# A change to a kernel

A Trainium2 kernel in raw Bass for eight cores. Each change is traced through the code before it is run; then its result is given, and at the end why.

## The inputs

The reference program's inputs, by name, type and shape, before any split over the cores:

~~~text
L0_attn_x: float32 [8, 256, 256]
L0_attn_wq: float32 [256, 2048]
L0_attn_wk: float32 [256, 2048]
L0_attn_wv: float32 [256, 2048]
L0_attn_conv_q: float32 [4, 2048]
L0_attn_conv_k: float32 [4, 2048]
L0_attn_conv_v: float32 [4, 2048]
L0_attn_wfa: float32 [256, 128]
L0_attn_wfb: float32 [128, 16]
L0_attn_wb: float32 [256, 16]
L0_attn_wga: float32 [256, 128]
L0_attn_wgb: float32 [128, 2048]
L0_attn_a_log: float32 [16]
L0_attn_dt_bias: float32 [16]
L0_attn_o_norm_w: float32 [128]
L0_attn_wo: float32 [2048, 256]
L0_attn_ln1_w: float32 [256]
L0_attn_ln2_w: float32 [256]
L0_attn_w_gate: float32 [256, 1024]
L0_attn_w_up: float32 [256, 1024]
L0_attn_w_down: float32 [1024, 256]
L0_ffn_router_w: float32 [256, 8]
L0_ffn_Wa: float32 [8, 256, 128]
L0_ffn_Wb: float32 [8, 128, 256]
~~~

## The kernel

This version passes the check below. Parts that the changes do not touch are left out, as marked.

~~~python
from contextlib import ExitStack
import concourse.bass as bass
from concourse import mybir
F32 = mybir.dt.float32
F32R = mybir.dt.float32r
U32 = mybir.dt.uint32
ALU = mybir.AluOpType
ACT = mybir.ActivationFunctionType
AX = mybir.AxisListType
LOG_EXP = "natural_log_exp_and_others"
SILU = "silu_and_others"
CORES = 8
P = 128
T, D = 256, 256
KT = D // P
TT_ = T // P
H, DH = 16, 128
TAPS = 4
NE, RANK = 8, 128
PAIRS = NE // 2
LOW, INNER = 128, 1024
NM = INNER // P
GM = 3
PER = 2
UNITS = H // PER
CH = PER * TT_
N = CH * P
WSLOTS = 4
OSLOTS = 2
SUB = 32
SUBS = P // SUB
BATCH = 2
# ... lines 33 to 40 stand in the diff
BLOCKS = BATCH * CH * SUBS
SETS = P // BLOCKS
WIDE = SUB // SETS
YSLOTS = 4
EPS = 1e-6
LN_EPS = 1e-5
FAR = -30720.0
def wait(eng, sem, value):
    if value > 0:
        eng.wait_ge(sem, value)
def spread(ap, shape, axis=2):
    return ap.unsqueeze(axis).to_broadcast(shape)
class Semaphores:
    def __init__(self, nc, ctx):
        self.nc, self.all = nc, {}
        ctx.callback(self.release)
    def __call__(self, name):
        if name not in self.all:
            self.all[name] = self.nc.alloc_semaphore(name=name)
        return self.all[name]
    def release(self):
        self.nc.clear_and_free_semaphores(list(self.all.values()))
        self.nc.all_engine_barrier()
class Tiles:
    pass
class Steps:
    def __init__(self, sem):
        self.sem, self.count = sem, 0
    def next(self):
        self.count += 1
        return self.sem, 1
    def wait(self, eng):
        eng.wait_ge(self.sem, self.count)
def three_products(nc, out, left, right, halves, first=True, last=True, right_low=None, **more):
    passes = [(a, b, k) for a, b in ((0, 0), (1, 0), (0, 1)) for k in range(halves)]
    for i, (a, b, k) in enumerate(passes):
        if right_low and (b, k) == (1, 0):
            nc.tensor.wait_ge(*right_low)
        done = nc.tensor.matmul(out, left(a, k), right(b, k), start=(first and i == 0),
                                stop=(last and i == len(passes) - 1), **more)
    return done
def by_chunk(x):
    return x.rearrange("p (c i) -> p c i", c=CH)
def half(ap, second):
    return ap.rearrange("p (b c) i -> p b c i", c=TT_)[:, :, second, :]
def by_tile(bank):
    return bank[:].rearrange("p (t d) -> p t d", t=TT_)
def allocate(nc, ctx):
    def sb(name, shape, dt=F32):
        place[name] = -(-nc.sbuf_base // 32) * 32
        return ctx.enter_context(nc.sbuf_tensor(name, shape, dt))
    def rounded(name, room, at, shape):
        return nc.alloc_sbuf_tensor_at(name, shape, F32R, offset=place[room] + 4 * at)[:]
    place = {}
    g = Tiles()
    g.f_stats = sb("f_stats", [P, TT_, 6])
    g.f_mv = sb("f_mv", [P, TT_, 2])
    g.a_stats = sb("a_stats", [P, TT_, 6])
    g.a_mv = sb("a_mv", [P, TT_, 2])
    g.lnv = sb("lnv", [P, TT_])
# ... lines 101 to 137 left out
    g.q2sum = sb("u_q2sum", [P, UNITS * CH])
# ... lines 139 to 150 left out
    g.after = sb("after", [P, P])
# ... lines 152 to 177 left out
    g.taps = sb("conv_taps", [P, 3 * TAPS, H])
# ... lines 179 to 194 left out
    g.gm = [by_chunk(room[:, i * N:(i + 1) * N]) for i in range(GM)]
# ... lines 196 to 199 left out
    g.Pt = sb("Pt", [P, UNITS, CH, P])
    g.Lt = sb("Lt", [P, UNITS, CH, P])
    g.Kd = sb("Kd", [P, UNITS, PER, DH])
# ... lines 203 to 212 left out
    g.Vn = [by_chunk(x[:]) for x in g.hc]
    g.U = [by_chunk(x[:]) for x in g.conv[0:2]]
    g.St = sb("St", [P, PER, DH])
    g.QS = sb("QS", [P, CH, DH])
    g.O = by_chunk(g.conv[2][:])
    g.OG = g.xnT[:].rearrange("p k t -> p (k t)")
    g.og_parts = [rounded("og_hi", "experts_or_gates", 0, [P, UNITS, N]), rounded("og_lo", "Pt", 0, [P, UNITS, N])]
# ... lines 220 to 229 left out
    g.up_parts = [rounded("up_hi", "Lt", 0, [P, KT, INNER]), rounded("up_lo", low, size, [P, KT, INNER])]
    g.down_parts = [rounded("down_hi", "Lt", size, [P, NM, D]), rounded("down_lo", low, 2 * size, [P, NM, D])]
# ... lines 232 to 238 left out
    g.bank = [ctx.enter_context(nc.psum_tensor(f"bank{i}", [P, N], F32)) for i in range(8)]
# ... lines 240 to 272 left out
def norm_vector(nc, dve, g, S, n, x):
    stats_vector(nc, dve, g, S, n, x, "f", g.f_stats, g.f_mv)
    dve.wait_ge(S("rstd"), n + 1)
    for t in range(TT_):
        nc.vector.tensor_scalar(g.xn[:, t, :], x[:, t, :], g.f_mv[:, t, 0:1], g.rstd[:, t:t + 1], ALU.subtract,
                                ALU.mult).then_inc(S("xn"), 1)
    nc.vector.tensor_tensor(g.q1[:], g.f_mv[:, :, 1], g.rstd[:], ALU.mult).then_inc(*g.v.next())
    g.v.wait(dve)
    nc.vector.tensor_tensor(g.q2[:], g.q1[:], g.rstd[:], ALU.mult).then_inc(*g.v.next())
    g.v.wait(dve)
    nc.vector.tensor_scalar(g.q3[:], g.q2[:], float(D), 1e-24, ALU.mult, ALU.max).then_inc(S("q3"), 1)
def router_vector(nc, dve, g, S, n):
# ... lines 285 to 300 left out
    nc.vector.tensor_tensor(g.diff2[:], g.diff[:], spread(g.rn[:, :], [P, TT_, NE]), ALU.mult
# ... lines 302 to 314 left out
    nc.vector.tensor_tensor(g.chosen[:], g.ex[:], g.hits[:], ALU.mult).then_inc(*g.v.next())
# ... lines 316 to 320 left out
    nc.vector.scalar_tensor_tensor(out=g.comb[:], in0=g.chosen[:], scalar=0.5,
                                   in1=spread(g.rtotal[:, :], [P, TT_, NE]), op0=ALU.mult, op1=ALU.mult
                                   ).then_inc(*g.v.next())
    g.v.wait(dve)
def weigh(nc, dve, g, S, n, e, x, out):
    dve.wait_ge(S("down"), n * NE + e + 1)
    for t in range(TT_):
        if e > 0:
            dve.wait_ge(S("weighed"), (n * NE + e - 1) * TT_ + t + 1)
        nc.vector.scalar_tensor_tensor(
            out=out[:, t, :], in0=down_bank(g, n, e)[:, t * D:(t + 1) * D], scalar=g.comb[:, t, e:e + 1],
            in1=(x if e == 0 else out)[:, t, :], op0=ALU.mult, op1=ALU.add).then_inc(S("weighed"), 1)
# ... lines 333 to 350 left out
def taps_vector(nc, dve, g, S):
    dve.wait_ge(S("conv_T"), 1)
    for c in range(3):
        last = nc.vector.tensor_copy(g.taps[:, c * TAPS:(c + 1) * TAPS, :],
# ... lines 355 to 402 left out
def first_tensor(nc, pe, g, S):
# ... lines 404 to 409 left out
    warm(nc, g, 2)
# ... lines 411 to 420 left out
    def down(p):
        pe.wait_ge(S(f"first_down_in{2 * p}"), 16)
        pe.wait_ge(S("hc"), p + 1)
        for i in range(2):
# ... lines 425 to 430 left out
            last.then_inc(S("down"), 1)
# ... lines 432 to 434 left out
    for p in range(PAIRS):
        if p + 2 < PAIRS:
            up(p + 2)
        down(p)
        if p == 1:
            taps_tensor(nc, pe, g, S)
def second_tensor(nc, pe, g, S):
# ... lines 442 to 447 left out
    warm(nc, g, 7)
# ... lines 449 to 459 left out
    def down(p):
# ... lines 461 to 463 left out
        for i in range(2):
# ... lines 465 to 470 left out
            last.then_inc(S("down"), 1)
# ... lines 472 to 475 left out
    for p in range(PAIRS):
        if p + 2 < PAIRS:
            up(p + 2)
        down(p)
# ... lines 480 to 491 left out
def gates_vector(nc, dve, g, S):
# ... lines 493 to 502 left out
    for t in range(TT_):
        nc.vector.tensor_scalar(g.xn[:, t, :], g.x1[:, t, :], g.a_mv[:, t, 0:1], g.both[:, t:t + 1],
                                ALU.subtract, ALU.mult).then_inc(S("hid"), 1)
    dve.wait_ge(S("rstd2"), 1)
    for t in range(TT_):
        nc.vector.tensor_scalar(g.res[:, t, :], g.x1[:, t, :], g.a_mv[:, t, 0:1], g.rstd2[:, t:t + 1],
                                ALU.subtract, ALU.mult)
# ... lines 510 to 515 left out
    nc.vector.tensor_scalar(g.zb[:], g.bank[4][:, TT_ * H:2 * TT_ * H].rearrange("p (t h) -> p t h", t=TT_), -1.0, 80.0,
                            ALU.mult, ALU.min).then_inc(S("zb"), 1)
# ... lines 518 to 522 left out
    nc.vector.scalar_tensor_tensor(out=g.decay[:].rearrange("p h t -> p t h"), in0=g.softplus[:], scalar=-1.0,
                                   in1=spread(g.ea[:, :], [P, TT_, H], 1), op0=ALU.mult, op1=ALU.mult
                                   ).then_inc(S("g"), 1)
def beta_vector(nc, dve, g, S):
# ... lines 527 to 531 left out
    nc.vector.tensor_scalar(g.neg_eg[:], g.eg[:], -1.0, None, ALU.mult)
# ... lines 533 to 557 left out
def warm(nc, g, products, bank=7):
    for _ in range(products):
        nc.tensor.matmul(g.bank[bank][:, 0:P], g.ident[:], g.ident[:], start=True, stop=True)
# ... lines 561 to 566 left out
def gates_tensor(nc, pe, g, S):
    pe.wait_ge(S("taps_T"), 1)
    warm(nc, g, 18)
# ... lines 570 to 575 left out
    warm(nc, g, 4)
    pe.wait_ge(S("hT"), 1)
    pe.wait_ge(S("small_in"), SMALL_LOADS * 16)
    for w, bank in ((g.wfa, 6), (g.wga, 5)):
# ... lines 580 to 596 left out
def decay_matrix(nc, pe, g, S, u):
# ... lines 598 to 601 left out
    wait(pe, S("Pt"), u - 1)
    bank = g.bank[6 + u % 2]
# ... lines 604 to 611 left out
def turn_inverses(nc, pe, g, S, u):
    pe.wait_ge(S(f"flat_in{u % YSLOTS}"), (u // YSLOTS + 1) * 16)
    wait(pe, S("R1"), u - 1)
    nc.tensor.transpose(turned_bank(g, u)[:, 0:P], g.flat[u % YSLOTS][:].rearrange("p s x -> p (s x)"), g.ident[:]
                        ).then_inc(S("YT"), 1)
def merge_pairs(nc, pe, g, S, a):
    pe.wait_ge(S("TT"), a + 1)
    for c in range(CH):
        for q in (0, 2):
            last = nc.tensor.matmul(g.bank[1][sub(q + 1), c * SUB:(c + 1) * SUB], g.Lt[sub(q), a, c, sub(q + 1)],
                                    g.TT[sub(q), c, sub(0)], start=True, stop=True,
                                    tile_position=(q * SUB, (q + 1) * SUB))
    last.then_inc(S("F"), 1)
def turn_values(nc, pe, g, S, a):
    wait(pe, S("Vn"), a)
    for j in range(CH):
        last = nc.tensor.transpose(g.bank[0][:, j * P:(j + 1) * P], g.vT[:, a, j * P:(j + 1) * P], g.ident[:])
    last.then_inc(S("VT"), 1)
def finish_pairs(nc, pe, g, S, a):
    Y, bM = g.Y[a % YSLOTS], g.bank[1]
    pe.wait_ge(S(f"y_in{a % YSLOTS}"), (a // YSLOTS + 1) * 16 * SUBS)
    pe.wait_ge(S("F1"), a + 1)
    for c in range(CH):
        for q in (0, 2):
            nc.tensor.matmul(bM[sub(q), c * SUB:(c + 1) * SUB], g.F1[sub(q + 1), c, :], Y[sub(q + 1), c, sub(q + 1)],
                             start=True, stop=True, tile_position=((q + 1) * SUB, q * SUB))
        last = nc.tensor.matmul(bM[sub(1), (CH + c) * SUB:(CH + c + 1) * SUB], Y[sub(1), c, sub(1)],
                                g.F1[sub(1), c, :], start=True, stop=True, tile_position=(SUB, SUB))
    last.then_inc(S("X"), 1)
def merge_halves(nc, pe, g, S, a):
    pe.wait_ge(S("merged"), a + 1)
    for c in range(CH):
        last = nc.tensor.matmul(g.bank[1][LOW_HALF, c * 2 * SUB:(c + 1) * 2 * SUB], g.Lt[UP, a, c, LOW_HALF],
                                g.TT[UP, c, :], start=True, stop=True, tile_position=(0, 2 * SUB))
    last.then_inc(S("F'"), 1)
def finish_halves(nc, pe, g, S, a):
    pe.wait_ge(S("F2"), a + 1)
    for c in range(CH):
        last = nc.tensor.matmul(g.bank[1][UP, c * 2 * SUB:(c + 1) * 2 * SUB], g.F2[LOW_HALF, c, :],
                                g.Y[a % YSLOTS][LOW_HALF, c, LOW_HALF], start=True, stop=True,
                                tile_position=(2 * SUB, 0))
    last.then_inc(S("X'"), 1)
def copy_inverses(nc, act, g, S, u):
    act.wait_ge(S("YT"), u + 1)
    wait(act, S("F'"), u)
    act.wait_ge(S("blank"), 1)
    turned = turned_bank(g, u)[:, 0:P].rearrange("p (c i) -> p c i", c=CH)
    nc.scalar.activation(g.TT[sub(1), :, sub(1)], turned[sub(1)], ACT.Copy)
    nc.scalar.activation(g.TT[:, :, sub(0)], turned, ACT.Copy).then_inc(S("TT"), 1)
def copy_pairs(nc, act, g, S, a):
    act.wait_ge(S("F"), a + 1)
    for q in (1, 3):
        last = nc.scalar.activation(g.F1[sub(q)], g.bank[1][sub(q), 0:CH * SUB].rearrange("p (c i) -> p c i", c=CH),
                                    ACT.Copy)
    last.then_inc(S("F1"), 1)
def copy_merged(nc, act, g, S, a):
    act.wait_ge(S("X"), a + 1)
    nc.scalar.activation(g.TT[sub(1), :, sub(0)],
                         g.bank[1][sub(1), CH * SUB:2 * CH * SUB].rearrange("p (c i) -> p c i", c=CH),
                         ACT.Copy, scale=-1.0)
    for q in (2, 0):
        last = nc.scalar.activation(g.Y[a % YSLOTS][sub(q), :, sub(q + 1)],
                                    g.bank[1][sub(q), 0:CH * SUB].rearrange("p (c i) -> p c i", c=CH), ACT.Copy,
                                    scale=-1.0)
        if q == 2:
            last.then_inc(S("merged"), 1)
def copy_lower_half(nc, act, g, S, a):
    act.wait_ge(S("F'"), a + 1)
    nc.scalar.activation(g.F2[LOW_HALF], g.bank[1][LOW_HALF, 0:CH * 2 * SUB].rearrange("p (c i) -> p c i", c=CH),
                         ACT.Copy).then_inc(S("F2"), 1)
def copy_halves(nc, act, g, S, a):
    act.wait_ge(S("X'"), a + 1)
    nc.scalar.activation(g.Y[a % YSLOTS][UP, :, LOW_HALF],
                         g.bank[1][UP, 0:CH * 2 * SUB].rearrange("p (c i) -> p c i", c=CH), ACT.Copy, scale=-1.0
                         ).then_inc(S("Y"), 1)
def cols(u):
    return slice(u * CH, (u + 1) * CH)
# ... lines 689 to 694 stand in the diff
        if step == 0:
            dve.wait_ge(S("tap"), 3 * u + c + 1)
        else:
            dve.wait_ge(S("taps"), taps_done(u, c, step))
        for hh in range(PER):
            at = hh * T
            out = g.conv[c][:, at + s:at + T]
            last = nc.vector.scalar_tensor_tensor(
                out=out, in0=g.bank[c][:, at:at + T - s],
                scalar=g.taps[:, c * TAPS + TAPS - 1 - s, u * PER + hh:u * PER + hh + 1], in1=out, op0=ALU.mult,
                op1=ALU.add)
        last.then_inc(S("taps"), 1)
    def norm_sums(u):
        dve.wait_ge(S("k2"), u + 1)
        nc.vector.tensor_scalar(g.ssq[:, cols(u)], g.k2[:, cols(u)], EPS, None, ALU.add).then_inc(S("ssq"), 1)
    def norm_inverse(u):
        dve.wait_ge(S("ssq"), u + 1)
        nc.vector.reciprocal(g.rk[:, cols(u)], g.ssq[:, cols(u)]).then_inc(*g.v.next())
    def norm_beta(u):
        g.v.wait(dve)
        nc.vector.tensor_tensor(g.cs[:, cols(u)], g.rk[:, cols(u)],
                                g.beta[:].rearrange("p h t -> p (h t)")[:, cols(u)], ALU.mult).then_inc(*g.v.next())
    def lower(u):
        dve.wait_ge(S("KK"), u + 1)
        g.v.wait(dve)
        dve.wait_ge(S("Pt"), u + 1)
        for j in range(CH):
            last = nc.vector.scalar_tensor_tensor(
# ... lines 723 to 733 stand in the diff
        if u == 2:
            beta_vector(nc, dve, g, S)
    for r in range(1, UNITS + 1):
        front, u = r < UNITS, r - 1
        if front:
            tap(r, 0, 0)
        norm_sums(u)
        if front:
            tap(r, 0, 1)
        norm_inverse(u)
        if front:
            tap(r, 0, 2)
        norm_beta(u)
        if front:
            tap(r, 1, 0)
        lower(u)
# ... lines 750 to 757 stand in the diff
                dve.wait_ge(S("taps"), taps_done(r, 2))
                nc.vector.tensor_tensor(g.conv[2][:], g.conv[2][:], g.second[:], ALU.add).then_inc(S("v_sum"), 1)
def front_scalar(nc, act, g, S):
    def tap(u, c):
        act.wait_ge(S("qkv"), 3 * u + c + 1)
        wait(act, S("qkv_silu"), 3 * (u - 1) + c + 1)
        for s, room in ((0, g.conv[c]), (1, g.second))[:TAPS - VECTOR_TAPS[c]]:
            if s:
                act.wait_ge(S("second_blank"), 1)
                wait(act, S("v_sum"), u)
            for hh in range(PER):
                at = hh * T
                last = nc.scalar.activation(room[:, at + s:at + T], g.bank[c][:, at:at + T - s], ACT.Copy,
                                            scale=g.taps[:, c * TAPS + TAPS - 1 - s, u * PER + hh:u * PER + hh + 1])
        last.then_inc(S("tap"), 1)
    def silu(u, c):
        if c < 2:
            act.wait_ge(S("taps"), taps_done(u, c))
        else:
            act.wait_ge(S("v_sum"), u + 1)
        nc.scalar.activation((g.qT, g.kT, g.vT)[c][:, u, :], g.conv[c][:], ACT.Silu).then_inc(S("qkv_silu"), 1)
    def squares(u, bank, ready, room, sums, done):
        act.wait_ge(S(ready), u + 1)
        for j in range(CH):
            last = nc.scalar.activation(room[:, j, :], bank[:, j * P:(j + 1) * P], ACT.Square,
                                        accum_out=sums[:, u * CH + j:u * CH + j + 1])
        last.then_inc(S(done), 1)
    def keys(u):
        act.wait_ge(S("Pt"), u + 1)
        for i in range(PER):
            j = i * TT_
            last = nc.scalar.activation(g.Kd[:, u, i, :], g.bank[3][:, j * P:(j + 1) * P], ACT.Copy,
                                        scale=g.Pt[:, u, j, P - 1:P])
        last.then_inc(S("Kd"), 1)
    def decays(u):
        act.wait_ge(S("D"), u + 1)
        nc.scalar.activation(g.Pt[:, u], by_chunk(g.bank[6 + u % 2][:]), ACT.Exp).then_inc(S("Pt"), 1)
    def square_room(u):
        return by_chunk(g.gT[:, u, :]) if u < UNITS - 1 else by_chunk(g.conv[2][:])
    def gate(u):
        act.wait_ge(S("gate"), u + 1)
        wait(act, S("q2s"), u + (u < UNITS - 1))
        nc.scalar.activation(g.gT[:, u, :], g.bank[7][:], ACT.Silu).then_inc(S("gT"), 1)
    act.wait_ge(S("taps_T"), 1)
    tap(0, 0)
    gate_functions(nc, act, g, S)
    tap(0, 1)
    act.wait_ge(S("sums"), 1)
    nc.scalar.activation(g.eg[:], g.bank[4][:, P:P + H * TT_], ACT.Exp).then_inc(S("eg"), 1)
    tap(0, 2)
    for u in range(UNITS):
        decays(u)
    nc.scalar.preload_act_table_set(SILU)
    act.wait_ge(S("down"), NE)
    for c in range(2):
        silu(0, c)
    for r in range(1, UNITS + 1):
# ... lines 815 to 843 stand in the diff
        wait(pe, S("taps"), taps_done(u - 1, c))
        for hh in range(PER):
            for k in range(KT):
                last = nc.tensor.matmul(g.bank[c][:, hh * T:(hh + 1) * T],
                                        g.wqkv[:, u % WSLOTS, c, k, hh * DH:(hh + 1) * DH], g.hT[:, k, :],
                                        start=(k == 0), stop=(k == KT - 1))
        last.then_inc(S("qkv"), 1)
    def turn(u, bank, x, name):
        for j in range(CH):
            last = nc.tensor.transpose(bank[:, j * P:(j + 1) * P], x[:, u, j * P:(j + 1) * P], g.ident[:])
        last.then_inc(S(name), 1)
    def products(u, bank, x, name):
        for j in range(CH):
            at = slice(j * P, (j + 1) * P)
            last = nc.tensor.matmul(bank[:, at], g.kT[:, u, at], x[:, u, at], start=True, stop=True)
        last.then_inc(S(name), 1)
    def gate(u):
        wait(pe, S("gT"), u)
        for hh in range(PER):
            last = nc.tensor.matmul(g.bank[7][:, hh * T:(hh + 1) * T], g.wgb[:, u % WSLOTS, hh * DH:(hh + 1) * DH],
                                    g.gateT[:], start=True, stop=True)
        last.then_inc(S("gate"), 1)
    project(0, 0)
    gate_products(nc, pe, g, S)
    project(0, 1)
    decay_sums(nc, pe, g, S)
    project(0, 2)
    for u in range(UNITS):
        decay_matrix(nc, pe, g, S, u)
    for r in range(1, UNITS + 1):
        front, u = r < UNITS, r - 1
        if front:
            project(r, 0)
        if r == 1:
            project(r, 1)
# ... lines 879 to 893 stand in the diff
        if u == 0:
# ... lines 895 to 918 stand in the diff
    return 2 * sum(SHARE[:z + 1])
def pool_steps(z):
    return 2 * sum(SUB - 1 - x for x in SHARE[:z + 1])
def invert(eng, ops, own, outer, g, S, z, j):
    Lb, Y = g.Lb[lb_slot(z)], g.Yb[:, z]
    if j == 0:
        eng.wait_ge(S(f"lb_in{lb_slot(z)}"), (z // 3 + 1) * 16 * SETS)
    elif j == SHARE[z]:
        eng.wait_ge(S("vector_inv"), vector_steps(z))
    width = j // SETS + 1
    shape = [P, width, SUB - 1 - j]
    terms = outer[:, 0:shape[1] * shape[2]].rearrange("b (x i) -> b x i", x=width)
    wait(eng, own.sem, own.count)
    ops.tensor_tensor(terms, spread(Lb[:, j, j + 1:], shape, 1), spread(Y[:, 0:width, j], shape), ALU.mult
                      ).then_inc(*own.next())
    own.wait(eng)
    ops.tensor_tensor(Y[:, 0:width, j + 1:], Y[:, 0:width, j + 1:], terms, ALU.subtract).then_inc(*own.next())
SPLIT_UNITS = UNITS - 2
def back_vector(nc, dve, g, S):
    turns = [(z, j) for z in range(BATCHES) for j in range(SHARE[z])]
    steps = Steps(S("vector_inv"))
    def some_steps(r, part):
        if r < len(ROUND_STEPS):
            for _ in range(min(ROUND_STEPS[r][part], len(turns))):
                invert(dve, nc.vector, steps, g.outer[1], g, S, *turns.pop(0))
    def add_projected(p, hh):
        dve.wait_ge(S("proj"), p * PER + hh + 1)
        dve.wait_ge(S("fo"), p + 1)
        wait(dve, S("added"), p * PER + hh)
        for t in range(TT_):
            j = hh * TT_ + t
            last = nc.vector.scalar_tensor_tensor(
                out=g.res[:, t, :], in0=g.bank[6 + hh][:, t * D:(t + 1) * D],
                scalar=g.fo[:, p * CH + j:p * CH + j + 1], in1=g.res[:, t, :], op0=ALU.mult, op1=ALU.add)
            if t == TT_ - 1 or (p, hh) == (UNITS - 1, PER - 1):
                last.then_inc(S("added"), 1)
    for r in range(UNITS + 3):
        a, b, o, p = r, r - 1, r - 2, r - 3
        if 0 <= b < UNITS:
            dve.wait_ge(S("W0"), b + 1)
            wait(dve, S("Om"), b - 1)
            nc.vector.tensor_tensor(half(g.U[b % 2], 0), half(by_chunk(g.bank[2][:]), 0),
                                    spread(g.cs[:, cols(b)].rearrange("p (b c) -> p b c", c=TT_)[:, :, 0],
                                           [P, PER, DH]), ALU.mult).then_inc(S("U0"), 1)
        if p >= UNITS - 2:
            add_projected(p, 0)
        some_steps(r, 0)
        if a < UNITS:
            dve.wait_ge(S("VT"), a + 1)
            dve.wait_ge(S("nk"), 1)
            wait(dve, S("W1"), a - 1)
            nc.vector.tensor_tensor(g.Vn[a % 2], by_chunk(g.bank[0][:]),
                                    spread(g.nk[:, cols(a)], [P, CH, DH]), ALU.mult).then_inc(S("Vn"), 1)
        some_steps(r, 1)
        if 0 <= o < UNITS:
            dve.wait_ge(S("OT"), o + 1)
            dve.wait_ge(S("gT"), o + 1)
            if o == UNITS - 1:
                dve.wait_ge(S("proj"), o * PER)
            nc.vector.scalar_tensor_tensor(out=g.bank[5][:] if o < SPLIT_UNITS else g.OG, in0=g.bank[5][:],
                                           scalar=g.onorm[:, 0:1], in1=g.gT[:, o, :], op0=ALU.mult, op1=ALU.mult
                                           ).then_inc(S("OG"), 1)
        if 0 <= p < UNITS - 2:
            add_projected(p, 0)
        if 0 <= b < UNITS:
            dve.wait_ge(S("KS"), b + 1)
            for j in (1, 3):
                last = nc.vector.scalar_tensor_tensor(
                    out=g.Vn[b % 2][:, j, :], in0=g.bank[3][:, j * DH:(j + 1) * DH],
                    scalar=g.neg_eg[:, b * CH + j:b * CH + j + 1], in1=g.Vn[b % 2][:, j, :], op0=ALU.mult, op1=ALU.add)
            last.then_inc(S("R1"), 1)
        if 0 <= o < SPLIT_UNITS:
            dve.wait_ge(S("split_high"), 2 * o + 1)
            nc.vector.tensor_tensor(g.og_parts[1][:, o, :], g.bank[5][:], g.og_parts[0][:, o, :].bitcast(F32), ALU.subtract
                                    ).then_inc(S("split_low"), 1)
        if 0 <= b < UNITS:
            dve.wait_ge(S("W1"), b + 1)
            nc.vector.tensor_tensor(half(g.U[b % 2], 1), half(by_chunk(g.bank[2][:]), 1),
                                    spread(g.cs[:, cols(b)].rearrange("p (b c) -> p b c", c=TT_)[:, :, 1],
                                           [P, PER, DH]), ALU.mult).then_inc(S("U1"), 1)
        if 0 <= o < UNITS:
            dve.wait_ge(S("so"), o + 1)
            dve.wait_ge(S("cq"), 1)
            nc.vector.scalar_tensor_tensor(out=g.eo[:, cols(o)], in0=g.so[:, cols(o)], scalar=1.0 / DH,
# ... lines 1003 to 1009 stand in the diff
        if 0 <= o < SPLIT_UNITS:
            dve.wait_ge(S("split_high"), 2 * o + 2)
            nc.vector.tensor_tensor(g.wo_lo[:, o % OSLOTS], g.wo[:, o % OSLOTS], g.wo_hi[:, o].bitcast(F32), ALU.subtract
                                    ).then_inc(S("split_low"), 1)
        if 0 <= b < UNITS:
            dve.wait_ge(S("Om"), b + 1)
            dve.wait_ge(S("QSo"), b + 1)
            wait(dve, S("OT"), b)
            wait(dve, S("so"), b)
# ... lines 1019 to 1025 stand in the diff
    nc.scalar.activation(g.nk[:], g.lnk[:], ACT.Exp, scale=0.5).then_inc(S("nk"), 1)
def back_scalar(nc, act, g, S):
    for r in range(1, UNITS + 2):
        a, b, o = r, r - 1, r - 2
        if a < UNITS:
            copy_pairs(nc, act, g, S, a)
        if a < UNITS:
            copy_merged(nc, act, g, S, a)
        if 0 <= b < UNITS:
            act.wait_ge(S("S"), b + 1)
            nc.scalar.activation(g.St[:], half(by_chunk(g.bank[2][:]), 1), ACT.Copy).then_inc(S("St"), 1)
        if a < UNITS:
            copy_lower_half(nc, act, g, S, a)
        if 0 <= o < SPLIT_UNITS:
            act.wait_ge(S("OG"), o + 1)
            nc.scalar.activation(g.og_parts[0][:, o, :], g.bank[5][:], ACT.Copy).then_inc(S("split_high"), 1)
        if 0 <= o < UNITS:
            act.wait_ge(S("O"), o + 1)
            for j in range(CH):
                last = nc.scalar.activation(g.vT[:, o, j * P:(j + 1) * P], g.O[:, j, :], ACT.Square,
                                            accum_out=g.so[:, o * CH + j:o * CH + j + 1])
            last.then_inc(S("so"), 1)
        if 0 <= b < UNITS:
            act.wait_ge(S("QSm"), b + 1)
            wait(act, S("O"), b)
            act.wait_ge(S("QS_blank"), 1)
            for j in (1, 3):
                last = nc.scalar.activation(g.QS[:, j, :], g.bank[4][:, j * DH:(j + 1) * DH], ACT.Copy,
                                            scale=g.eg[:, b * CH + j:b * CH + j + 1])
            last.then_inc(S("QSo"), 1)
        if a < UNITS:
            copy_halves(nc, act, g, S, a)
        if 0 <= o < SPLIT_UNITS:
            act.wait_ge(S(f"wo_in{o % OSLOTS}"), (o // OSLOTS + 1) * 16)
            nc.scalar.activation(g.wo_hi[:, o], g.wo[:, o % OSLOTS], ACT.Copy).then_inc(S("split_high"), 1)
        if a + 1 < UNITS:
            copy_inverses(nc, act, g, S, a + 1)
        if 0 <= o < UNITS:
            act.wait_ge(S("eo"), o + 1)
            nc.scalar.activation(g.lno[:, cols(o)], g.eo[:, cols(o)], ACT.Ln).then_inc(*g.a.next())
            g.a.wait(act)
            nc.scalar.activation(g.fo[:, cols(o)], g.lno[:, cols(o)], ACT.Exp, scale=-0.5).then_inc(S("fo"), 1)
def back_tensor(nc, pe, g, S):
    bW, bS, bO = g.bank[2], g.bank[3], g.bank[4]
    def project(o, hh, tiles=range(TT_)):
        pe.wait_ge(S(f"wo_in{o % OSLOTS}"), (o // OSLOTS + 1) * 16)
        pe.wait_ge(S("OG"), o + 1)
        wait(pe, S("added"), (o - 1) * PER + hh + 1 if o else 0)
        if o == 0:
            pe.wait_ge(S("gT"), UNITS)
            pe.wait_ge(S("QK"), UNITS)
        if o < SPLIT_UNITS:
            pe.wait_ge(S("split_low"), 2 * o + 2)
        for t in tiles:
            j = hh * TT_ + t
            out = g.bank[6 + hh][:, t * D:(t + 1) * D]
            if o < SPLIT_UNITS:
                last = three_products(nc, out, lambda part, k: g.og_parts[part][:, o, j * P:(j + 1) * P],
                                      lambda part, k: (g.wo_hi[:, o], g.wo_lo[:, o % OSLOTS])[part][:, hh, :], 1)
            else:
# ... lines 1086 to 1089 left out
    def turn_next(a):
        turn_values(nc, pe, g, S, a)
        turn_inverses(nc, pe, g, S, a)
    pe.wait_ge(S("Kd"), UNITS)
    turn_next(1)
    for r in range(1, UNITS + 2):
# ... lines 1096 to 1101 left out
            wait(pe, S("U1"), b)
            for j in (0, 2):
                last = nc.tensor.matmul(bW[:, j * DH:(j + 1) * DH], Yb[:, j, :], Vn[:, j, :], start=True, stop=True)
            last.then_inc(S("W0"), 1)
        if merge:
            merge_pairs(nc, pe, g, S, a)
        if write:
            project(p, 0)
        elif merge:
            warm(nc, g, 3)
        if read:
            pe.wait_ge(S("O"), o + 1)
            wait(pe, S("OG"), o)
            for j in range(CH):
                last = nc.tensor.transpose(g.bank[5][:, j * P:(j + 1) * P], g.O[:, j, :], g.ident[:])
            last.then_inc(S("OT"), 1)
        if merge:
            finish_pairs(nc, pe, g, S, a)
        if carry:
            pe.wait_ge(S("U0"), b + 1)
            for i, j in enumerate((0, 2)):
                last = nc.tensor.matmul(bW[:, (j + 1) * DH:(j + 2) * DH], g.Kd[:, b, i, :], U[:, j, :], start=True,
                                        stop=True)
            last.then_inc(S("S"), 1)
        if write:
            project(p, 1, [0])
        elif merge:
            warm(nc, g, 2)
        if merge:
            merge_halves(nc, pe, g, S, a)
        if carry:
            pe.wait_ge(S("St"), b + 1)
            wait(pe, S("R1"), b)
            wait(pe, S("O"), b)
            if b == 0:
                pe.wait_ge(S("q2s"), UNITS)
            for x, bank, sem in ((g.kT, bS, "KS"), (g.qT, bO, "QSm")):
                for i, j in enumerate((1, 3)):
                    last = nc.tensor.matmul(bank[:, j * DH:(j + 1) * DH], x[:, b, j * P:(j + 1) * P], g.St[:, i, :],
                                            start=True, stop=True)
                last.then_inc(S(sem), 1)
        if merge:
            finish_halves(nc, pe, g, S, a)
        if carry:
            pe.wait_ge(S("R1"), b + 1)
            for j in (1, 3):
                last = nc.tensor.matmul(bW[:, j * DH:(j + 1) * DH], Yb[:, j, :], Vn[:, j, :], start=True, stop=True)
            last.then_inc(S("W1"), 1)
        if a + 1 < UNITS:
            turn_next(a + 1)
        if write:
            project(p, 1, [1])
        if r == UNITS + 1:
            warm(nc, g, 4, 0)
        if o >= UNITS - 2:
            project(o, 0)
        if o == UNITS - 1:
            project(o, 1)
        if not write and merge:
            warm(nc, g, 2)
# ... lines 1162 to 1169 stand in the diff
        if r == UNITS:
            project(o, 1)
def mlp_vector(nc, dve, g, S):
    dve.wait_ge(S("rms2"), 1)
    for t in range(TT_):
        last = nc.vector.tensor_scalar(g.xn[:, t, :], g.res[:, t, :], g.rms2[:, t:t + 1], None, ALU.mult)
    last.then_inc(S("h2"), 1)
    nc.vector.tensor_tensor(g.x2[:], g.x1[:], g.res[:], ALU.add).then_inc(S("x12"), 1)
    for k in range(KT):
        dve.wait_ge(S("h2T"), k + 1)
        nc.vector.scalar_tensor_tensor(out=g.h_parts[1][:, k, :], in0=g.bank[(0, 6)[k]][:, 0:T],
                                       scalar=g.ln2[:, k:k + 1], in1=g.h_parts[0][:, k, :].bitcast(F32), op0=ALU.mult, op1=ALU.subtract
                                       ).then_inc(S("h2_lo"), 1)
    for p in range(NM // 2):
        dve.wait_ge(S("silu"), p + 1)
        dve.wait_ge(S("mup"), p + 1)
        nc.vector.tensor_tensor(g.act_m[p % 2][:], g.bank[3 + p % 2][:], g.act_g[p % 2][:], ALU.mult
                                ).then_inc(S("act_m"), 1)
        dve.wait_ge(S("act_hi"), p + 1)
        wait(dve, S("mdown"), p - 1)
        nc.vector.tensor_tensor(g.act_lo[p % 2], g.act_m[p % 2][:], g.act_hi[p % 2].bitcast(F32), ALU.subtract
                                ).then_inc(S("act_lo"), 1)
    dve.wait_ge(S("mdown"), NM // 2)
    dve.wait_ge(S("x12"), 1)
    nc.vector.tensor_tensor(g.x2[:], g.x2[:], by_tile(g.bank[5]), ALU.add).then_inc(S("x2"), 1)
    dve.wait_ge(S("x2"), 1)
def mlp_scalar(nc, act, g, S):
    for t in range(TT_):
        act.wait_ge(S("added"), UNITS * PER + t)
        last = nc.scalar.activation(g.act_g[0][:, t * D:(t + 1) * D], g.res[:, t, :], ACT.Square,
                                    accum_out=g.ms[:, t:t + 1])
    last.then_inc(S("ms"), 1)
    act.wait_ge(S("ms"), 1)
    nc.scalar.activation(g.lnm[:], g.ms[:], ACT.Ln, scale=1.0 / D, bias=EPS).then_inc(*g.a.next())
    g.a.wait(act)
    nc.scalar.activation(g.rms2[:], g.lnm[:], ACT.Exp, scale=-0.5).then_inc(S("rms2"), 1)
    nc.scalar.preload_act_table_set(SILU)
    act.wait_ge(S("h2x"), 1)
    for k in range(KT):
        nc.scalar.activation(g.h_parts[0][:, k, :], g.bank[(0, 6)[k]][:, 0:T], ACT.Copy, scale=g.ln2[:, k:k + 1]
                             ).then_inc(S("h2T"), 1)
    for p in range(NM // 2 + 1):
        if p < NM // 2:
            act.wait_ge(S("mgate"), p + 1)
            wait(act, S("act_m"), p - 1)
            nc.scalar.activation(g.act_g[p % 2][:], g.bank[1 + p % 2][:], ACT.Silu).then_inc(S("silu"), 1)
        if p > 0:
            act.wait_ge(S("act_m"), p)
            wait(act, S("mdown"), p - 2)
            nc.scalar.activation(g.act_hi[(p - 1) % 2], g.act_m[(p - 1) % 2][:], ACT.Copy).then_inc(S("act_hi"), 1)
    nc.scalar.preload_act_table_set(LOG_EXP)
def mlp_tensor(nc, pe, g, S):
    warm(nc, g, 4, 0)
    pe.wait_ge(S("added"), UNITS * PER + TT_ - 1)
    warm(nc, g, 7)
    pe.wait_ge(S("h2"), 1)
    for k in range(KT):
        for t in range(TT_):
            last = nc.tensor.transpose(g.bank[(0, 6)[k]][:, t * P:(t + 1) * P], g.xn[:, t, k * P:(k + 1) * P], g.ident[:])
    last.then_inc(S("h2x"), 1)
    warm(nc, g, 3)
    pe.wait_ge(S("h2T"), KT)
    def up(p):
        for w, bank, sem, used in ((g.gate_parts, 1, "mgate", "silu"), (g.up_parts, 3, "mup", "act_m")):
# ... lines 1234 to 1261 left out
    warm(nc, g, 15)
# ... lines 1263 to 1277 left out
def program(nc, d):
    with ExitStack() as ctx:
        S = Semaphores(nc, ctx)
# ... lines 1281 to 1285 left out
        def _(sp):
# ... lines 1287 to 1321 left out
            def blocks_out(u):
                sp.wait_ge(S("Lt"), u + 1)
                for s in range(SUBS):
                    sp.dma_start(Ld[u // BATCH, s, u % BATCH].rearrange("c r x -> r c x"),
                                 g.Lt[s * SUB:(s + 1) * SUB, u, :, s * SUB:(s + 1) * SUB]
# ... lines 1327 to 1351 left out
            def load_next_front(u):
                sp.wait_ge(S("qkv"), 3 * (u - WSLOTS) + 3)
                load_front(u)
                sp.wait_ge(S("gate"), u - WSLOTS + 1)
# ... lines 1356 to 1395 left out
        def _(pool):
# ... lines 1397 to 1423 left out
            def masked_decays(u):
                wait(pool, S("D"), u - GM + 1)
                nc.gpsimd.tensor_tensor(g.gm[u % GM], spread(g.upto[:, :], [P, CH, P], 1),
                                        spread(g.decay[:].rearrange("p h t -> p (h t)")[:, cols(u)], [P, CH, P]),
                                        ALU.mult).then_inc(S("gm"), 1)
            def sum_v(u):
                pool.wait_ge(S("taps"), taps_done(u, 2))
                nc.gpsimd.tensor_tensor(g.conv[2][:], g.conv[2][:], g.second[:], ALU.add).then_inc(S("v_sum"), 1)
            pool.wait_ge(S("down"), NE)
# ... lines 1433 to 1438 left out
            turns = [(z, j) for z in range(BATCHES) for j in range(SHARE[z], SUB - 1)]
# ... lines 1440 to 1461 left out
        def _(act):
# ... lines 1463 to 1465 left out
            nc.scalar.preload_act_table_set(LOG_EXP)
# ... lines 1467 to 1473 left out
        def _(pe):
            pe.wait_ge(S("masks"), 1)
            warm(nc, g, 14)
# ... lines 1477 to 1512 left out
~~~

## The check

Each version is built for the chip and then run in the instruction-level simulator with its race detector on. The run must end, and the outputs must be finite and agree with the reference within bounds. A version can fail by a data race, a semaphore race, a deadlock, NaN or inf, wrong values, a read of memory that it has not written, or a refusal by the build. The simulator fills memory that was never written with NaN and refuses most reads of bytes that still belong to an earlier tile.

## Change 1, to the kernel above

~~~diff
--- before.py
+++ after.py
@@ -33,8 +33,8 @@
 BATCHES = UNITS // BATCH
 POOL_SUMS = 6
 INVERT_STEPS = (6, 10, 10)
-SHARE = (0, 0, 9, 11)
-ROUND_STEPS = ((2, 7, 0, 0), (0, 3, 2, 2), (0, 1, 3, 0))
+SHARE = (0, 0, 10, 11)
+ROUND_STEPS = ((6, 4, 0, 0), (0, 3, 2, 1), (0, 1, 3, 1))
 FAR_BATCH = 2
 PIECES = 8
 PIECE = KT * INNER // PIECES
@@ -689,6 +689,11 @@
 VECTOR_TAPS = (3, 3, 2)
 def taps_done(u, c, steps=None):
     return u * sum(VECTOR_TAPS) + sum(VECTOR_TAPS[:c]) + (VECTOR_TAPS[c] if steps is None else steps)
+def scores(nc, dve, g, S, u):
+    dve.wait_ge(S("KQ"), u + 1)
+    dve.wait_ge(S("Kd"), u + 1)
+    dve.wait_ge(S("Lt"), u + 1)
+    nc.vector.tensor_tensor(g.Pt[:, u], by_chunk(g.bank[6][:]), g.Pt[:, u], ALU.mult).then_inc(S("QK"), 1)
 def front_vector(nc, dve, g, S):
     def tap(u, c, step):
         s = step + TAPS - VECTOR_TAPS[c]
@@ -723,11 +728,6 @@
                 out=g.Lt[:, u, j, :], in0=g.bank[5][:, j * P:(j + 1) * P], scalar=g.cs[:, u * CH + j:u * CH + j + 1],
                 in1=g.Pt[:, u, j, :], op0=ALU.mult, op1=ALU.mult)
         last.then_inc(S("Lt"), 1)
-    def scores(u):
-        dve.wait_ge(S("KQ"), u + 1)
-        dve.wait_ge(S("Kd"), u + 1)
-        dve.wait_ge(S("Lt"), u + 1)
-        nc.vector.tensor_tensor(g.Pt[:, u], by_chunk(g.bank[6][:]), g.Pt[:, u], ALU.mult).then_inc(S("QK"), 1)
     steps = [(0, c, step) for c in range(3) for step in range(VECTOR_TAPS[c])]
     for u in range(UNITS):
         tap(*steps[u])
@@ -750,8 +750,7 @@
         if front:
             tap(r, 1, 1)
             tap(r, 1, 2)
-        scores(u)
-        if front:
+            scores(nc, dve, g, S, u)
             tap(r, 2, 0)
             tap(r, 2, 1)
             if r >= POOL_SUMS:
@@ -815,29 +814,32 @@
         front, u = r < UNITS, r - 1
         if front:
             tap(r, 0)
+        if not front:
+            copy_inverses(nc, act, g, S, 0)
         squares(u, g.bank[3], "KT", g.Lt[:, u], g.k2, "k2")
         if front:
             tap(r, 1)
-        else:
-            copy_inverses(nc, act, g, S, 0)
-        keys(u)
-        silu(u, 2)
-        if front:
+            keys(u)
+            silu(u, 2)
             silu(r, 0)
-        else:
-            copy_pairs(nc, act, g, S, 0)
-            gate(u)
-            key_lengths(nc, act, g, S)
-            copy_merged(nc, act, g, S, 0)
-        act.wait_ge(S("down"), NE)
-        squares(u, g.bank[4], "QT", square_room(u), g.q2sum, "q2s")
-        if front:
+            act.wait_ge(S("down"), NE)
+            squares(u, g.bank[4], "QT", square_room(u), g.q2sum, "q2s")
             tap(r, 2)
             silu(r, 1)
             gate(u)
+    u = UNITS - 1
+    copy_pairs(nc, act, g, S, 0)
+    silu(u, 2)
+    gate(u)
+    copy_merged(nc, act, g, S, 0)
+    nc.scalar.preload_act_table_set(LOG_EXP)
     copy_lower_half(nc, act, g, S, 0)
+    key_lengths(nc, act, g, S)
     copy_halves(nc, act, g, S, 0)
+    keys(u)
     copy_inverses(nc, act, g, S, 1)
+    act.wait_ge(S("down"), NE)
+    squares(u, g.bank[4], "QT", square_room(u), g.q2sum, "q2s")
 def front_tensor(nc, pe, g, S):
     def project(u, c):
         pe.wait_ge(S(f"unit_in{u % WSLOTS}"), (u // WSLOTS + 1) * 64)
@@ -879,15 +881,17 @@
         wait(pe, S("k2"), u)
         wait(pe, S("Kd"), u)
         if not front:
-            warm(nc, g, 7, 3)
+            warm(nc, g, 6, 3)
+            pe.wait_ge(S("taps"), taps_done(UNITS - 1, 1))
+            turn_inverses(nc, pe, g, S, 0)
         pe.wait_ge(S("qkv_silu"), 3 * u + 2)
         turn(u, g.bank[3], g.kT, "KT")
         wait(pe, S("Lt"), u)
         products(u, g.bank[5], g.kT, "KK")
         if not front:
+            merge_pairs(nc, pe, g, S, 0)
             gate(u)
-            pe.wait_ge(S("taps"), taps_done(UNITS - 1, 1))
-            turn_inverses(nc, pe, g, S, 0)
+            finish_pairs(nc, pe, g, S, 0)
         if front and r > 1:
             project(r, 1)
         wait(pe, S("q2s"), u)
@@ -895,24 +899,19 @@
             pe.wait_ge(S("eg"), 1)
         turn(u, g.bank[4], g.qT, "QT")
         if not front:
-            merge_pairs(nc, pe, g, S, 0)
+            turn_values(nc, pe, g, S, 0)
+            merge_halves(nc, pe, g, S, 0)
         wait(pe, S("QK"), u)
         if u == 0:
             pe.wait_ge(S("Pt"), UNITS)
         products(u, g.bank[6], g.qT, "KQ")
-        if not front:
-            turn_values(nc, pe, g, S, 0)
-            finish_pairs(nc, pe, g, S, 0)
         if front:
             project(r, 2)
         if front:
             gate(u)
+    finish_halves(nc, pe, g, S, 0)
     pe.wait_ge(S("taps"), taps_done(UNITS - 1, 2))
-    warm(nc, g, 8, 2)
-    merge_halves(nc, pe, g, S, 0)
-    warm(nc, g, 3, 2)
-    finish_halves(nc, pe, g, S, 0)
-    warm(nc, g, 3, 2)
+    warm(nc, g, 4, 2)
 def lb_slot(z):
     return z % 3
 def vector_steps(z):
@@ -1003,7 +1002,8 @@
                                            in1=g.cq[:, cols(o)], op0=ALU.mult, op1=ALU.add).then_inc(S("eo"), 1)
         if 0 <= p < UNITS:
             add_projected(p, 1)
-        if r == 0:
+        if r == 1:
+            scores(nc, dve, g, S, UNITS - 1)
             dve.wait_ge(S("q2s"), UNITS)
             nc.vector.tensor_scalar(g.cq[:], g.q2sum[:], EPS, float(DH) * EPS, ALU.add, ALU.mult).then_inc(S("cq"), 1)
         some_steps(r, 2)
@@ -1019,7 +1019,6 @@
             nc.vector.tensor_tensor(g.O, by_chunk(g.bank[4][:]), g.QS[:], ALU.add).then_inc(S("O"), 1)
         some_steps(r, 3)
 def key_lengths(nc, act, g, S):
-    nc.scalar.preload_act_table_set(LOG_EXP)
     act.wait_ge(S("ssq"), UNITS)
     nc.scalar.activation(g.lnk[:], g.ssq[:], ACT.Ln).then_inc(*g.a.next())
     g.a.wait(act)
@@ -1162,8 +1161,7 @@
         if carry:
             pe.wait_ge(S("U1"), b + 1)
             pe.wait_ge(S("QSo"), b + 1)
-            if b == 0:
-                pe.wait_ge(S("QK"), UNITS)
+            pe.wait_ge(S("QK"), b + 1)
             for j in range(CH):
                 last = nc.tensor.matmul(bO[:, j * DH:(j + 1) * DH], g.Pt[:, b, j, :], U[:, j, :], start=True, stop=True)
             last.then_inc(S("Om"), 1)
~~~

### Trace

1. Hunks in order.
 - SHARE and ROUND_STEPS: split of inverse steps between DVE and Pool (Yb, outer[1], `vector_inv`).
 - `scores` becomes a module function (bank 6, Pt, `QK`).
 - Front DVE: `scores` runs only while `front`.
 - Front ACT: new order at r=8 (TT, F1, F2, Y, bank 1, bank 3, bank 7, conv[2]) and one table preload moved.
 - Front PE: r=8 order of `turn_inverses`, `merge_pairs`, `finish_pairs`, `turn_values`, `merge_halves`, `finish_halves`; warm counts change on banks 3 and 2.
 - Back DVE: `scores` of unit 7 and `cq` move to r==1.
 - `key_lengths` loses its preload.
 - Back PE: `QK` wait becomes `b + 1` each round.

2. Counts. UNITS = 16/2 = 8, CH = 4, BLOCKS = 2·4·4 = 32, SETS = 4, BATCHES = 4. DVE turns are 10 for z=2 and 11 for z=3, in all 21. ROUND_STEPS sums to 10 + 6 + 5 = 21, so every turn is popped. Round 0 does exactly z=2, j=0..9; rounds 1 and 2 do z=3. Pool starts z=2 at j=10, where `eng.wait_ge(S("vector_inv"), vector_steps(z))` needs 2·10 = 20, and z=3 at j=11 needs 42. Both are full totals, and each turn increments twice. For z=0 and 1, j=0 takes the `lb_in` branch. The handover stays consistent.

3. Does DVE round 0 block before Vn? Part 0 now has six z=2 turns before `dve.wait_ge(S("VT"), a + 1)`. They wait on `lb_in2`, fed from Lt of units 4 and 5. Those were produced in front rounds 5 and 6, so no later DVE work is needed. z=3 begins in round 1 part 1, as before, and needs Lt 8, already made by `lower(7)`.

4. Sequences at r=8, u=7.
 PE: warm bank 3, taps wait, YT 1, KT 8, KK 8, F 1, gate 8, X 1, QT 8, VT 1, F' 1, KQ 8, X' 1, warm bank 2.
 ACT: TT 1, k2 8, F1 1, silu(7,2), gT 8, merged 1, F2 1, nk, Y 1, Kd 8, TT 2, q2s 8.
 DVE: ssq 8, rk, cs, Lt 8, then back r=0.

5. Can these three block in a cycle? YT 1 needs `flat_in0` and taps_done(7,1), both from earlier work on the engines. TT 1 needs YT 1. KT 8 needs `qkv_silu` 23, given by `silu(7,1)` in ACT round 7. k2 8 needs KT 8; F needs TT 1; F1 needs F. PE `gate(7)` needs gT 7; ACT `gate(7)` needs gate 8 and q2s 7. PE `finish_pairs` needs F1 1, which ACT gives before it needs gate 8. `copy_merged` needs X; `merge_halves` needs `merged`. `wait(pe, S("QK"), u)` needs 7, and `scores(6)` ran in DVE round 7. F2 needs F'; `finish_halves` needs F2; nk needs ssq 8; `copy_halves` needs X'. No cycle appears among these lines.

6. `turn_inverses(0)` moved ahead of KK 8. Could `flat_in0` depend on Lt 8? Its data belong to units 0 and 1, hence Lt 2, and Pool inverts z=0. The SP queue is in program order and `blocks_out(7)` waits for Lt 8; were the flat load of unit 0 issued behind it, PE would wait for itself. Lines 1327 to 1351 are left out, so this order is not visible and the point carries only uncertainty.

7. The tail past r=8. `copy_inverses(1)` needs YT 2. PE back start waits `Kd` 8, supplied by `keys(u)` one line before. Then `turn_values(1)` waits Vn 1: DVE r=0 needs VT 1 and nk 1, both already issued ahead. YT 2 follows, TT 2, then q2s 8 from `squares`. PE reaches its q2s wait only at KS of b=0, after merge_pairs(1), which needs TT 2. The chain moves forward.

8. DVE round 1: W0, U0, Vn(1), KS/R1, W1/U1, then `scores(nc, dve, g, S, UNITS - 1)`. It waits KQ 8, Kd 8, Lt 8, all earlier. q2s 8 is before back_scalar on ACT. Om of b=0 now waits `QK` 1, given in front round 1, so it does not wait on anything behind DVE's own Om wait. For b=7 `QK` 8 comes from round 1. `QK` has one incrementing engine in order 0..7, so Pt[:, b] is ready each time.

9. Does anything overwrite bank 6 or Pt[:,7] before the late `scores(7)`? The printed writer of bank 6 in the back part is `project`, whose o==0 call has `pe.wait_ge(S("QK"), UNITS)`. The warms there use banks 7 and 0. og_lo aliases Pt, but writes slots o = 0..5 only, each after O of that unit. Another reader, `keys(7)`, scales by Pt[:,7]; `scores` waits Kd 8. Ordered.

10. Bank 3: `keys(7)` now reads kT much later. After KT 8 PE's next printed writer of that bank is in the back part, and `pe.wait_ge(S("Kd"), UNITS)` precedes it. The body of `turned_bank` is left out. For unit 0 it cannot be bank 3 in the passing order, because there `keys(7)` still read KT data after `turn_inverses(0)`. The taps wait clears banks 0 and 1. Should it be one of those, `merge_pairs` waits TT 1 before bank 1 is written and before `turn_values` writes bank 0.

11. Bank 1 quadrants: pairs write 1 and 3, F1 reads them, finish writes 0, 2 and 1. `merged` follows the reads of quadrants 1 and 2, and F1 had closed quadrant 3, so `merge_halves` into 2 and 3 is free; the q=0 read may overlap, but in another quadrant, which the Trainium skill's PSUM page lets proceed together. `finish_halves` waits F2, issued behind the q=0 copy on ACT, a queue the same page calls strict FIFO.

12. Bank 4 and conv[2]: `squares` of QT writes conv[2] after `silu(7,2)` has read it on ACT. g.O is the same room; DVE writes O only after its r==1 q2s 8 wait, which sits earlier in the same round. QSm into bank 4 waits q2s 8. cq first serves eo at o=0, round 2, after it is made. Bank 2's warm follows taps_done(7,2).

13. Tables. Both Silu calls of unit 7 precede `preload_act_table_set(LOG_EXP)`; then Ln and Exp run with the set active. Copy is filler in every set per the Trainium skill's ScalarE page. Square already ran after that preload in the old order. `key_lengths` needs no preload of its own.

14. Left-out SP and Pool lines could also wait on QK 8 or q2s 8, now later; nothing printed shows it.

15. Weighing. No fault follows from the printed lines. The riskiest new access is the late read of bank 6 in `scores(7)`, closed by `pe.wait_ge(S("QK"), UNITS)` before `project`. The remaining doubt is a deadlock through the unseen DMA order. The forecast is a pass.

Verdict before the run: it passes the check (chance of passing: 70 in 100).

### Result

The version passed the check. It also gave the right result on a Trainium2 chip.

## Why change 1 passed

A near version deadlocked:

~~~text
DeadlockException: Deadlock detected!
simulate(): machine quiescent with 6 timeline(s) still parked — deadlock:
  Core 0: PE waits for ACT, ACT waits for PE.
  Core 0: PE is stuck at I-3148 (EventSemaphore, just before kernel.py:628): Kd (Sem192) is 7 and must be >= 8. ACT I-2267 (Activation, kernel.py:788) would add 1, but comes 4 instructions after I-2262, where ACT is stuck.
  Core 0: ACT is stuck at I-2262 (EventSemaphore, just before kernel.py:659): YT (Sem241) is 1 and must be >= 2. PE I-3154 (Matmult, kernel.py:615) would add 1, but comes 5 instructions after I-3148, where PE is stuck; 6 more instructions would add to it.
[cut]
~~~

From that version to this one:

~~~diff
--- before.py
+++ after.py
@@ -837,6 +837,6 @@
     key_lengths(nc, act, g, S)
     copy_halves(nc, act, g, S, 0)
+    keys(u)
     copy_inverses(nc, act, g, S, 1)
-    keys(u)
     act.wait_ge(S("down"), NE)
     squares(u, g.bank[4], "QT", square_room(u), g.q2sum, "q2s")
~~~

The change moves `keys(u)` of unit 7 to the tail of `front_scalar`, where its place against `copy_inverses(nc, act, g, S, 1)` decides whether PE and ACT can proceed.

`copy_inverses` for unit 1 begins with `act.wait_ge(S("YT"), u + 1)`, so it needs YT 2. That count comes from `turn_inverses` in `turn_next(1)`, which PE issues only after `pe.wait_ge(S("Kd"), UNITS)`. Kd 8 comes from `keys(u)` on ACT. `keys(u)` must therefore stand before the unit-1 copy in ACT's program, as it does: `keys(u)`, then `copy_inverses(nc, act, g, S, 1)`.

The near version had these two lines the other way round. Its message shows the cycle: PE holds with Kd at 7 needing 8, ACT holds with YT at 1 needing 2, and each missing increment lies behind the other engine's wait. In the kernel before the change, `keys(u)` ran inside the last front round, far ahead of the unit-1 copy.

The rule comes from the code and the message: each engine runs its own stream in order, so a wait must not stand ahead of an increment that its own release depends on.

The trace in hindsight. The forecast was right, and step 7 decided it: it sets Kd 8 from `keys(u)` before TT 2, the order the near version broke.

Slips:
- Step 6, "Its data belong to units 0 and 1": `flat[u % YSLOTS]` in slot 0 holds unit 0 here; the batch z=0 covers both, so its Lt 2 stands.
- Step 10, "reads kT": `keys` reads `g.bank[3]`.
- Step 13, "Both Silu calls of unit 7": there are four, `silu` for c = 0, 1, 2 and `gate(7)`; two are in the tail, and all precede the preload.

Steps 6, 10 (`turned_bank`) and 14 rested on left-out lines; the pass settles the deadlock doubts of 6 and 14. Step 15 ranked bank 6 first, not the `keys` order that the near version broke.

To carry over. When a change reorders one engine's program across a phase boundary, list for each moved increment the other engine's first wait on it, and check that no wait placed ahead of that increment is released only by work behind the other engine's wait.
